# A change to a kernel

A Trainium2 kernel in Tile. Each change is traced through the code before it is run; then its result is given, and at the end why.

## The inputs

The reference program's inputs, by name, type and shape:

~~~text
L0_attn_x: float32 [4, 512, 256]
L0_attn_wq_codes: float32 [256, 2048]
L0_attn_wq_scales: float32 [8, 2048]
L0_attn_bq: float32 [2048]
L0_attn_wk_codes: float32 [256, 2048]
L0_attn_wk_scales: float32 [8, 2048]
L0_attn_bk: float32 [2048]
L0_attn_wv_codes: float32 [256, 2048]
L0_attn_wv_scales: float32 [8, 2048]
L0_attn_bv: float32 [2048]
L0_attn_wo_codes: float32 [2048, 256]
L0_attn_wo_scales: float32 [64, 256]
L0_attn_bo: float32 [256]
L0_ffn_router_w: float32 [64, 256]
L0_ffn_router_bias: float32 [64]
L0_ffn_gate_w: float32 [64, 64, 256]
L0_ffn_up_w: float32 [64, 64, 256]
L0_ffn_down_w: float32 [64, 256, 64]
L0_ffn_sh_gate_w: float32 [2, 256, 256]
L0_ffn_sh_up_w: float32 [2, 256, 256]
L0_ffn_sh_down_w: float32 [2, 256, 256]
~~~

## The kernel

This version passes the check below.

~~~python
from contextlib import ExitStack
from itertools import cycle
import concourse.bass as bass
import concourse.tile as tile
from concourse import mybir
from concourse.masks import make_identity
from concourse._compat import with_exitstack
F32 = mybir.dt.float32
FR = mybir.dt.float32r
BF = mybir.dt.bfloat16
U32 = mybir.dt.uint32
AF = mybir.ActivationFunctionType
ALU = mybir.AluOpType
AX = mybir.AxisListType
PSUM = bass.MemoryType.PSUM
DRAM = bass.MemoryType.DRAM
B, S, D = 4, 512, 256
H, HD = 16, 128
N = B * S
NT = N // 128
TB = S // 128
E, K, F, CAP = 64, 4, 64, 32
G = E // 4
NSLOT = E * CAP
XW = D + 2 * E
NEG = -3.0e38
ISQ = 1.0 / (HD ** 0.5)
EPS = 1e-5
XB, HB, WB, PB, TBUF, SH2, WE1, WE2, NSA = 3, 2, 2, 5, 3, 2, 7, 8, 2
@with_exitstack
def macaron_kernel(ctx, tc, x_in, cqk_in, sqk_in, cvo_in, svo_in, bqkv_in, rows_in, rw_in, gu_in, dn_in, sh_in, out):
    nc = tc.nc
    PE, ACT, DVE, POOL = nc.tensor, nc.scalar, nc.vector, nc.gpsimd
    const = ctx.enter_context(tc.tile_pool(name="const", bufs=1))
    common = ctx.enter_context(tc.tile_pool(name="common", bufs=1))
    psum = ctx.enter_context(tc.tile_pool(name="psum", bufs=1, space=PSUM))
    dram = ctx.enter_context(tc.tile_pool(name="dram", bufs=1, space=DRAM))
    NB = dict(pj=3, s=2, pt=2, av=1)
    def bank(tag):
        t = psum.tile([128, 512], F32, name=tag, tag=tag, bufs=NB[tag])
        return t
    def mm3(o, lh, ll, rh, rl, start, stop):
        PE.matmul(o, lhsT=lh, rhs=rh, start=start, stop=False)
        PE.matmul(o, lhsT=lh, rhs=rl, start=False, stop=False)
        PE.matmul(o, lhsT=ll, rhs=rh, start=False, stop=stop)
    xs = const.tile([128, NT, D], F32)
    xv = x_in.rearrange("b (i p) d -> p (b i) d", p=128)
    for t in range(TB):
        (nc.sync if t % 2 == 0 else nc.scalar).dma_start(xs[:, t, :], xv[:, t, :])
    rw = const.tile([128, 2, E], F32)
    nc.scalar.dma_start(rw, rw_in)
    rbias = const.tile([128, E], F32)
    nc.sync.dma_start(rbias, rows_in[0:1, 0:E].partition_broadcast(128))
    bqkv = const.tile([128, 3, H], F32)
    nc.sync.dma_start(bqkv, bqkv_in)
    obias = const.tile([128, D], F32)
    ident = const.tile([128, 128], F32)
    make_identity(nc, ident)
    mhalf = const.tile([128, TB], F32)
    POOL.memset(mhalf, -0.5)
    trif = const.tile([E, E], F32)
    POOL.memset(trif, 1.0)
    POOL.affine_select(out=trif, in_=trif, pattern=[[1, E]], compare_op=ALU.is_gt, fill=0.0, base=0, channel_multiplier=-1)
    rampr = const.tile([E, S], F32)
    POOL.iota(rampr, pattern=[[-1, S]], base=N, channel_multiplier=0, allow_small_or_imprecise_dtypes=True)
    t4 = const.tile([128, NT], F32)
    POOL.iota(t4, pattern=[[K * 128, NT]], base=0, channel_multiplier=K, allow_small_or_imprecise_dtypes=True)
    before = const.tile([E, E], BF)
    POOL.tensor_copy(before, trif)
    identb = const.tile([128, 128], BF)
    POOL.tensor_copy(identb, ident)
    mask4 = const.tile([128, 4], F32)
    POOL.memset(mask4, 1.0)
    POOL.affine_select(out=mask4, in_=mask4, pattern=[[-32, 4]], compare_op=ALU.is_ge, fill=0.0, base=0, channel_multiplier=1)
    POOL.affine_select(out=mask4, in_=mask4, pattern=[[32, 4]], compare_op=ALU.is_ge, fill=0.0, base=31, channel_multiplier=-1)
    shh = const.tile([128, 3072], FR)
    shl = const.tile([128, 3072], FR)
    xw_d = [dram.tile([N + 1, XW], F32, name=f"xw{f}") for f in range(2)]
    z_d = [dram.tile([N * K, D], F32, name=f"z{f}") for f in range(2)]
    wqk_d = dram.tile([H, 128, 1024], F32)
    wvo_d = dram.tile([H // 2, 2, 128, 1024], F32)
    rt = [dict(cnt=None, top=None) for f in range(2)]
    nx = {}
    def layernorm(b, key, ffn, tag="pj", own=None):
        mv = common.tile([128, TB, 2], F32, name="mv", bufs=2)
        rs = common.tile([128, TB], F32, name="rs", bufs=2)
        rstd = common.tile([128, TB], F32, name="rstd", bufs=2)
        for i in range(TB):
            st = common.tile([128, 6], F32, name="st", bufs=2)
            DVE.bn_stats(st, xs[:, b * TB + i, :])
            DVE.bn_aggr(mv[:, i, :], st)
        DVE.tensor_scalar(rs, mv[:, :, 1], EPS, None, ALU.add)
        POOL.tensor_tensor(rstd, rs, mhalf, ALU.pow)
        yield
        xn = common.tile([128, TB, D], F32, name="xn", bufs=2)
        for i in range(TB):
            DVE.tensor_scalar(xn[:, i, :], xs[:, b * TB + i, :], mv[:, i, 0:1], rstd[:, i:i + 1], ALU.subtract, ALU.mult)
        yield
        xh, xl = [own.tile([128, 2, S], FR, name=nm_ + "o") if own is not None else
                  common.tile([128, 2, S], FR, name=nm_, bufs=XB) for nm_ in ("xh", "xl")]
        xf = common.tile([128, 2, S], F32, name="xf", bufs=1) if ffn else None
        for c in range(2):
            p = bank(tag)
            for i in range(TB):
                PE.transpose(p[:, i * 128:(i + 1) * 128], xn[:, i, c * 128:(c + 1) * 128], ident)
            if ffn:
                ACT.copy(xf[:, c, :], p)
            ACT.copy(xh[:, c, :], p)
            if ffn:
                POOL.tensor_tensor(xl[:, c, :], xf[:, c, :], xh[:, c, :].bitcast(F32), ALU.subtract)
            else:
                DVE.tensor_tensor(xl[:, c, :], p, xh[:, c, :].bitcast(F32), ALU.subtract)
            yield
        nx[key] = (xn, xf, xh, xl)
    def routing(f, b, tag="pj"):
        R = rt[f]
        xn, xf, _, _ = nx[f, b]
        nc.sync.dma_start(
            xw_d[f][b * S:(b + 1) * S, 0:D].rearrange("(i p) d -> p i d", p=128), xn)
        lg = bank(tag)
        lg3 = lg[:, 0:TB * E].rearrange("p (i e) -> p i e", e=E)
        for i in range(TB):
            for c in range(2):
                PE.matmul(lg3[:, i, :], lhsT=xf[:, c, i * 128:(i + 1) * 128], rhs=rw[:, c, :],
                          start=c == 0, stop=c == 1)
        lb = common.tile([128, TB, E], F32, name="lb")
        DVE.tensor_tensor(lb, lg3, rbias[:, None, :].to_broadcast([128, TB, E]), ALU.add)
        mx = common.tile([128, TB], F32, name="mx")
        DVE.tensor_reduce(mx, lg3, AX.X, ALU.max)
        ex = common.tile([128, TB, E], F32, name="ex")
        DVE.tensor_tensor(ex, lg3, mx[:, :, None].to_broadcast([128, TB, E]), ALU.subtract)
        yield
        m8 = common.tile([128, TB, 8], F32, name="m8")
        for i in range(TB):
            DVE.max(m8[:, i, :], lb[:, i, :])
        POOL.memset(m8[:, :, K:8], NEG)
        mr = common.tile([128, TB, E], F32, name="mr")
        for i in range(TB):
            DVE.match_replace(mr[:, i, :], m8[:, i, :], lb[:, i, :], -3.3e38)
        sel = common.tile([128, TB, E], BF, name="sel")
        DVE.tensor_tensor(sel, lb, mr, ALU.not_equal)
        yield
        tp = psum.tile([128, 1024], BF, name="selp", tag=tag, bufs=NB[tag])
        for i in range(TB):
            PE.transpose(tp[0:E, i * 128:(i + 1) * 128], sel[:, i, :], identb)
        wk = common.tile([E, CAP + S], F32, name="wk")
        if R["top"] is None:
            POOL.memset(wk[:, 0:CAP], 0.0)
        else:
            DVE.tensor_copy(wk[:, 0:CAP], R["top"])
        DVE.scalar_tensor_tensor(wk[:, CAP:CAP + S], rampr, float(-b * S), tp[0:E, 0:S], ALU.add, ALU.mult)
        selt = common.tile([E, S], BF, name="selt")
        ACT.copy(selt, tp[0:E, 0:S])
        top = common.tile([E, CAP], F32, name="top", bufs=2)
        for r in range(CAP // 8):
            DVE.max(top[:, 8 * r:8 * r + 8], wk)
            if r < CAP // 8 - 1:
                DVE.match_replace(wk, top[:, 8 * r:8 * r + 8], wk, -1.0)
        R["top"] = top
        yield
        wd = common.tile([128, TB, 2, E], F32, name="wd")
        ACT.activation(ex, ex, AF.Exp)
        DVE.tensor_tensor(ex, ex, sel, ALU.mult)
        sm = common.tile([128, TB], F32, name="sm")
        DVE.tensor_reduce(sm, ex, AX.X, ALU.add)
        rsm = common.tile([128, TB], F32, name="rsm")
        DVE.reciprocal(rsm, sm)
        DVE.scalar_tensor_tensor(wd[:, :, 0, :], ex, 0.5, rsm[:, :, None].to_broadcast([128, TB, E]), ALU.mult, ALU.mult)
        kp = bank(tag)
        kp3 = kp[:, 0:TB * E].rearrange("p (i e) -> p i e", e=E)
        for i in range(TB):
            PE.matmul(kp3[:, i, :], lhsT=selt[:, i * 128:(i + 1) * 128], rhs=before, start=True, stop=True)
        DVE.tensor_tensor(wd[:, :, 1, :], kp3, t4[:, b * TB:(b + 1) * TB, None].to_broadcast([128, TB, E]), ALU.add)
        nc.sync.dma_start(
            xw_d[f][b * S:(b + 1) * S, D:XW].rearrange("(i p) e -> p i e", p=128),
            wd.rearrange("p i u e -> p i (u e)"))
        yield
    HS = S // 2
    def shared_ffn(f, b, tags=("pj",), eng=POOL):
        _, _, xh, xl = nx[f, b]
        tg = cycle(tags)
        for half in range(2):
            ts_ = slice(half * HS, half * HS + HS)
            hh = common.tile([128, 4, HS], FR, name="hh", bufs=HB)
            hl = common.tile([128, 4, HS], FR, name="hl", bufs=HB)
            for fc in range(4):
                gp = bank(next(tg))
                for base in (0, 1):
                    o = gp[:, base * HS:base * HS + HS]
                    for c in range(2):
                        sl = slice(base * 1024 + c * 512 + fc * 128, base * 1024 + c * 512 + fc * 128 + 128)
                        mm3(o, shh[:, sl], shl[:, sl], xh[:, c, ts_], xl[:, c, ts_], c == 0, c == 1)
                sg = common.tile([128, HS], F32, name="sg", bufs=2)
                ACT.activation(sg, gp[:, 0:HS], AF.Silu)
                hf = common.tile([128, HS], F32, name="hf", bufs=2)
                DVE.tensor_tensor(hf, sg, gp[:, HS:2 * HS], ALU.mult)
                ACT.copy(hh[:, fc, :], hf)
                eng.tensor_tensor(hl[:, fc, :], hf, hh[:, fc, :].bitcast(F32), ALU.subtract)
                yield
            op = bank(next(tg))
            for i in range(2):
                for fc in range(4):
                    sl = slice(i * 128, (i + 1) * 128)
                    ws = slice(2048 + fc * 256, 2048 + fc * 256 + 256)
                    mm3(op[:, i * D:i * D + D], hh[:, fc, sl], hl[:, fc, sl], shh[:, ws], shl[:, ws], fc == 0, fc == 3)
            t0 = b * TB + half * 2
            xt = xs[:, t0:t0 + 2, :]
            DVE.scalar_tensor_tensor(xt, op.rearrange("p (i d) -> p i d", i=2), 0.5, xt, ALU.mult, ALU.add)
            yield
    ZR = 512
    def clear(f, pool):
        zero = pool.tile([128, D], F32, name="zero")
        POOL.memset(zero, 0.0)
        for q in range(N * K // ZR):
            nc.sync.dma_start(
                z_d[f][q * ZR:(q + 1) * ZR, :].rearrange("(p r) d -> p r d", p=128),
                zero[:, None, :].to_broadcast([128, ZR // 128, D]))
            yield
    def experts(f, pool, wbufs):
        R = rt[f]
        tp = bank("pt")
        PE.transpose(tp[0:CAP, 0:E], R["top"], ident[0:E, 0:E])
        tki = pool.tile([128, G], U32, name="tki")
        tv = tp[0:CAP, 0:E].rearrange("c (g j) -> c j g", j=4)
        tk = pool.tile([128, G], F32, name="tk")
        for j in range(4):
            DVE.tensor_scalar(tk[32 * j:32 * j + 32, :], tv[:, j, :], 0.0, -1.0, ALU.max, ALU.mult)
        DVE.tensor_scalar(tki, tk, float(N), None, ALU.add)
        scat = []
        T = {}
        yield
        def take(g):
            wgu = pool.tile([128, 2, 4, 2 * F], F32, name="wgu", bufs=wbufs)
            nc.sync.dma_start(wgu, gu_in[g])
            if g % 2 == 0:
                wdn = pool.tile([128, 4, D], F32, name="wdn", bufs=(wbufs + 1) // 2)
                nc.sync.dma_start(wdn, dn_in[g // 2])
                T["dn"] = wdn
            wdn = T["dn"]
            xg = pool.tile([128, XW], F32, name="xg", bufs=6)
            POOL.indirect_dma_start(out=xg, out_offset=None, in_=xw_d[f],
                                    in_offset=bass.IndirectOffsetOnAxis(ap=tki[:, g:g + 1], axis=0))
            T[g] = [wgu, wdn, xg]
        def turn(g):
            xg = T[g][2]
            tp = bank("pt")
            for c in range(2):
                PE.transpose(tp[:, c * 128:(c + 1) * 128], xg[:, c * 128:(c + 1) * 128], ident)
            xgt = pool.tile([128, 2, 128], F32, name="xgt", bufs=3)
            ACT.copy(xgt.rearrange("p c s -> p (c s)"), tp[:, 0:256])
            T[g].append(xgt)
        def widen(g):
            wgu, _, xg, xgt = T[g]
            gu = bank("s")
            for c in range(2):
                for j in range(4):
                    PE.matmul(gu[32 * j:32 * j + 32, 0:2 * F], lhsT=xgt[:, c, 32 * j:32 * j + 32],
                              rhs=wgu[:, c, j, :], start=c == 0, stop=c == 1)
            sg = pool.tile([128, F], F32, name="esg", bufs=2)
            ACT.activation(sg, gu[:, 0:F], AF.Silu)
            if g % 2 == 0:
                T["h", g // 2] = pool.tile([128, 2, F], F32, name="eh", bufs=2)
            hi = DVE.tensor_tensor(T["h", g // 2][:, g % 2, :], sg, gu[:, F:2 * F], ALU.mult).ins
            with tc.issue_after(hi):
                wp = pool.tile([128, 2, 4], F32, name="wp", bufs=2)
                xv_ = xg[:, D:XW].rearrange("p (u e) -> p u e", u=2)[:, :, 4 * g:4 * g + 4]
                DVE.tensor_tensor(wp, xv_, mask4[:, None, :].to_broadcast([128, 2, 4]), ALU.mult)
                wsl = pool.tile([128, 2], F32, name="wsl", bufs=5)
                DVE.tensor_reduce(wsl, wp, AX.X, ALU.add)
                dst = pool.tile([128, 1], U32, name="dst", bufs=5)
                DVE.tensor_copy(dst, wsl[:, 1:2])
            T[g] += [wsl, dst]
        def narrow(g):
            _, wdn, _, _, wsl, dst = T.pop(g)
            hb = slice(64 * (g % 2), 64 * (g % 2) + 64)
            if g % 2 == 0:
                hp = bank("av")
                PE.transpose(hp[:, 0:128], T.pop(("h", g // 2)).rearrange("p u f -> p (u f)"), ident)
                ht = pool.tile([128, 128], F32, name="eht", bufs=2)
                ACT.copy(ht, hp[:, 0:128])
                T["ht"] = ht
            ht = T["ht"]
            yp = bank("pt")
            for j in range(4):
                PE.matmul(yp[32 * j:32 * j + 32, 0:D], lhsT=ht[hb, 32 * j:32 * j + 32], rhs=wdn[hb, j, :],
                          start=True, stop=True)
            ys = pool.tile([128, D], F32, name="ys", bufs=4)
            DVE.tensor_scalar(ys, yp[:, 0:D], wsl[:, 0:1], None, ALU.mult)
            ins = POOL.indirect_dma_start(out=z_d[f], out_offset=bass.IndirectOffsetOnAxis(ap=dst, axis=0),
                                          in_=ys, in_offset=None, bounds_check=N * K - 1, oob_is_err=False).ins
            for p in scat:
                tc.declare_no_dep(ins, p, reason="every result has a row of its own")
            scat.append(ins)
        for g in range(G + 6):
            for lag, fn in ((0, take), (3, turn), (4, widen), (6, narrow)):
                if 0 <= g - lag < G:
                    fn(g - lag)
            yield
    def combine(f, b, pool, tag, bufs, store):
        for i in range(TB):
            t = b * TB + i
            gz = pool.tile([128, K, D], F32, name="gz", tag=tag, bufs=bufs)
            nc.sync.dma_start(gz, z_d[f][t * 128 * K:(t + 1) * 128 * K, :].rearrange("(p k) d -> p k d", k=K))
            for k in range(K):
                DVE.tensor_tensor(xs[:, t, :], xs[:, t, :], gz[:, k, :], ALU.add)
            if store:
                nc.sync.dma_start(out[b, i * 128:(i + 1) * 128, :], xs[:, t, :])
            yield
    st_ = {}
    def product(codes, scales, factor=None):
        wc = wpools[0].tile([128, 512], F32, name="wc", bufs=2)
        nc.sync.dma_start(wc, codes)
        ws = wpools[0].tile([128, 512], F32, name="wsc", bufs=2)
        for q in range(4):
            nc.sync.dma_start(ws[32 * q:32 * q + 32, :], scales[q:q + 1, :].partition_broadcast(32))
        if factor is not None:
            POOL.tensor_scalar(ws[:, 0:256], ws[:, 0:256], factor, None, ALU.mult)
        POOL.tensor_tensor(wc, wc, ws, ALU.mult)
        return wc
    def split(w, hi, lo):
        ACT.copy(hi, w)
        POOL.tensor_tensor(lo, w, hi.bitcast(F32), ALU.subtract)
    def head_weights(b, h):
        wqk = wpools[h % 2].tile([128, 2, 2, 256], FR, name="wqk")
        flat = wqk.rearrange("p m u f -> p (m u f)").bitcast(F32)
        if b == 0:
            wc = product(cqk_in[h], sqk_in[h], ISQ)
            split(wc.rearrange("p (m f) -> p m f", m=2), wqk[:, :, 0, :], wqk[:, :, 1, :])
            nc.sync.dma_start(wqk_d[h], flat)
        else:
            nc.sync.dma_start(flat, wqk_d[h])
        st_[b, h, "w"] = wqk
        st_[b, h, "qk"] = [None, None]
    def pair_weights(b, pr):
        t = []
        for m, name in ((0, "wv"), (1, "wo")):
            w = wpools[pr % 2].tile([128, 2, 2, 256], FR, name=name)
            flat = w.rearrange("p u c f -> p (u c f)").bitcast(F32)
            if b == 0:
                wc = product(cvo_in[pr, m], svo_in[pr, m])
                split(wc, w[:, 0].rearrange("p c f -> p (c f)"), w[:, 1].rearrange("p c f -> p (c f)"))
                nc.sync.dma_start(wvo_d[pr, m], flat)
                if m == 1:
                    st_[pr, "wo"] = wc
            else:
                nc.sync.dma_start(flat, wvo_d[pr, m])
            t.append(w)
        st_[b, pr] = t
    def bias_out(pr):
        wc = st_.pop((pr, "wo"))
        bp = bank("pj")
        for h in range(2):
            bvb = common.tile([128, 128], F32, name="bvb", bufs=2)
            DVE.tensor_copy(bvb, bqkv[:, 2, 2 * pr + h:2 * pr + h + 1].to_broadcast([128, 128]))
            PE.matmul(bp[:, 0:D], lhsT=bvb, rhs=wc[:, h * 256:h * 256 + 256], start=h == 0, stop=h == 1)
        DVE.tensor_tensor(obias, obias, bp[:, 0:D], ALU.add)
    def project_v(b, pr, i2):
        _, _, xh, xl = nx["a", b]
        wv = st_[b, pr][0]
        if i2 == 0:
            st_[b, pr] += [at.tile([128, TB, 256], FR, name=nm_, bufs=2) for nm_ in ("vh", "vl")]
        vh, vl = st_[b, pr][2:4]
        p = bank("pj")
        for i in range(2):
            sl = slice((2 * i2 + i) * 128, (2 * i2 + i + 1) * 128)
            for c in range(2):
                mm3(p[:, i * 256:(i + 1) * 256], xh[:, c, sl], xl[:, c, sl],
                    wv[:, 0, c, :], wv[:, 1, c, :], c == 0, c == 1)
        vs = slice(2 * i2, 2 * i2 + 2)
        p3 = p.rearrange("p (i f) -> p i f", i=2)
        ACT.copy(vh[:, vs, :], p3)
        DVE.tensor_tensor(vl[:, vs, :], p3, vh[:, vs, :].bitcast(F32), ALU.subtract)
    def project_qk(b, h, m, at):
        _, _, xh, xl = nx["a", b]
        wqk = st_[b, h, "w"]
        p = bank("pj")
        for c in range(2):
            cs = slice(c * 128, c * 128 + 128)
            mm3(p, wqk[:, m, 0, cs], wqk[:, m, 1, cs], xh[:, c, :], xl[:, c, :], c == 0, c == 1)
        th = at.tile([128, S], FR, name=f"qkh{m}", bufs=2)
        tl = at.tile([128, S], FR, name=f"qkl{m}", bufs=2)
        bias = bqkv[:, m, h:h + 1]
        ACT.activation(th, p, AF.Identity, bias=bias)
        DVE.scalar_tensor_tensor(tl, p, bias, th.bitcast(F32), ALU.add, ALU.subtract)
        st_[b, h, "qk"][m] = (th, tl)
    def scores(u, j, at):
        b, h, hf_ = u
        (qh, ql), (kh, kl) = st_[b, h, "qk"]
        if j == 0:
            st_[u] = dict(p=[], sums=at.tile([128, 2], F32, name="sums", bufs=4),
                          rec=at.tile([128, 2], F32, name="rec", bufs=4))
        i = 2 * hf_ + j
        sl = slice(i * 128, (i + 1) * 128)
        sp = bank("s")
        mm3(sp, qh[:, sl], ql[:, sl], kh, kl, True, True)
        nm = at.tile([128, 1], F32, name="nm", bufs=4)
        DVE.tensor_reduce(nm, sp, AX.X, ALU.max, negate=True)
        p = at.tile([128, S], F32, name="p", bufs=PB)
        ACT.activation(p, sp, AF.Exp, bias=nm, accum_out=st_[u]["sums"][:, j:j + 1])
        st_[u]["p"].append(p)
    def turn_p(u, j, at):
        t = st_[u]
        pt = bank("pt")
        for c in range(2):
            for i in range(2):
                kc = 2 * j + c
                PE.transpose(pt[:, c * 256 + i * 128:c * 256 + (i + 1) * 128],
                             t["p"][i][:, kc * 128:(kc + 1) * 128], ident)
        th = at.tile([128, 2, 256], FR, name="pth", bufs=TBUF)
        tl = at.tile([128, 2, 256], FR, name="ptl", bufs=TBUF)
        pt3 = pt.rearrange("p (c q) -> p c q", c=2)
        ACT.copy(th, pt3)
        DVE.tensor_tensor(tl, pt3, th.bitcast(F32), ALU.subtract)
        t["pt", j] = (th, tl)
        if j == 1:
            DVE.reciprocal(t["rec"], t["sums"])
    def attend(u, j, at):
        b, h, hf_ = u
        t = st_[u]
        hs = slice((h % 2) * 128, (h % 2) * 128 + 128)
        _, _, vh, vl = st_[b, h // 2]
        th, tl = t["pt", j]
        if j == 0:
            t["av"] = bank("av")[:, 0:256]
        for c in range(2):
            kc = 2 * j + c
            mm3(t["av"], vh[:, kc, hs], vl[:, kc, hs], th[:, c, :], tl[:, c, :], kc == 0, kc == TB - 1)
        if j == 1:
            ah = at.tile([128, 256], FR, name="ah", bufs=2)
            al = at.tile([128, 256], FR, name="al", bufs=2)
            ACT.copy(ah, t["av"])
            DVE.tensor_tensor(al, t["av"], ah.bitcast(F32), ALU.subtract)
            t["a"] = (ah, al)
    def project_out(u, j):
        b, h, hf_ = u
        t = st_[u]
        ah, al = t["a"]
        wo = st_[b, h // 2][1]
        sl = slice(j * 128, (j + 1) * 128)
        op = bank("pj")[:, 0:D]
        mm3(op, ah[:, sl], al[:, sl], wo[:, 0, h % 2, :], wo[:, 1, h % 2, :], True, True)
        xt = xs[:, b * TB + 2 * hf_ + j, :]
        DVE.scalar_tensor_tensor(xt, op, t["rec"][:, j:j + 1], xt, ALU.mult, ALU.add)
        if j == 1:
            del st_[u]
    def chain(*gens):
        for g_ in gens:
            yield from g_
    def run(*gens):
        for g_ in gens:
            for _ in g_:
                pass
    def out_bias(b):
        xb = xs[:, b * TB:(b + 1) * TB, :]
        DVE.tensor_tensor(xb, xb, obias[:, None, :].to_broadcast([128, TB, D]), ALU.add)
        yield
    def lazy(fn, *args):
        yield from fn(*args)
    def weave(*gens):
        todo = sorted((((k + 0.5) / n, q) for q, (_, n) in enumerate(gens) for k in range(n)))
        for _, q in todo:
            next(gens[q][0], None)
            yield
        for g_, _ in gens:
            yield from g_
    c0 = ExitStack()
    wpools = [c0.enter_context(tc.tile_pool(name="weights0", bufs=1))]
    c1 = ExitStack()
    p1 = c1.enter_context(tc.tile_pool(name="ffn1", bufs=1))
    zrow = p1.tile([1, XW], F32, name="zrow", tag="xg", bufs=6)
    POOL.memset(zrow[:, 0:D + E], 0.0)
    POOL.memset(zrow[:, D + E:XW], float(N * K))
    shf = []
    for m in range(3):
        t = p1.tile([128, 1024], F32, name="shf", tag="wgu", bufs=WE1)
        nc.sync.dma_start(t, sh_in[:, m * 1024:(m + 1) * 1024])
        shf.append(t)
        if m == 0:
            nc.sync.dma_start(xs[:, TB:2 * TB, :], xv[:, TB:2 * TB, :])
    for b in range(2, B):
        nc.sync.dma_start(xs[:, b * TB:(b + 1) * TB, :], xv[:, b * TB:(b + 1) * TB, :])
    nc.sync.dma_start(obias, rows_in[0:1, E:E + D].partition_broadcast(128))
    for f in range(2):
        nc.sync.dma_start(xw_d[f][N:N + 1, :], zrow)
    def split_shared():
        for m in range(3):
            ms = slice(m * 1024, (m + 1) * 1024)
            ACT.copy(shh[:, ms], shf[m])
            POOL.tensor_tensor(shl[:, ms], shf[m], shh[:, ms].bitcast(F32), ALU.subtract)
            yield
    run(layernorm(0, (0, 0), True, "pt"))
    POOL.tensor_scalar(bqkv[:, 0, :], bqkv[:, 0, :], ISQ, None, ALU.mult)
    lns = chain(*[lazy(layernorm, b, (0, b), True, "pt", p1 if b == 3 else None) for b in range(1, B)])
    run(weave((lns, 4 * (B - 1)), (routing(0, 0, "s"), 4), (split_shared(), 3)))
    main = chain(*[lazy(routing, 0, b, "s") for b in range(1, B)])
    run(weave((main, 4 * (B - 1)), (chain(*[lazy(shared_ffn, 0, b, ("pj", "av", "pj")) for b in range(NSA)]), 10 * NSA),
              (clear(0, p1), 16)))
    run(weave((experts(0, p1, WE1), G + 7), (chain(*[lazy(shared_ffn, 0, b, ("pj",), DVE) for b in range(NSA, B - 1)]), 10 * (B - 1 - NSA))))
    run(combine(0, 0, p1, "wgu", WE1, False))
    head_weights(0, 0)
    pair_weights(0, 0)
    run(layernorm(0, ("a", 0), False, "pt"))
    run(shared_ffn(0, B - 1, ("pj",)))
    c1.close()
    wpools.append(c0.enter_context(tc.tile_pool(name="weights1", bufs=1)))
    c2 = ExitStack()
    at = c2.enter_context(tc.tile_pool(name="attn", bufs=1))
    heads = [(b, h) for b in range(B) for h in range(H)]
    bg = []
    def nsteps(first, last, gen, steps):
        bg.append([first, last, gen, steps, 0])
    for b in range(B):
        nsteps(max(16 * b, 16) - 1, max(16 * b, 16), lazy(out_bias, b), 1)
    nsteps(0, 9, chain(*[lazy(combine, 0, b, common, "gz", 1, False) for b in range(1, B)]), 12)
    nsteps(20, 30, lazy(clear, 1, at), 16)
    for b in range(1, B):
        nsteps(16 * b - 6, 16 * b - 3, lazy(layernorm, b, ("a", b), False), 4)
    for b in range(B - 1):
        e0 = 16 * (b + 1) + 2
        gens = [lazy(layernorm, b, (1, b), True), lazy(routing, 1, b)]
        n = 8
        if b < SH2:
            gens.append(lazy(shared_ffn, 1, b))
            n += 10
        nsteps(e0, e0 + 12, chain(*gens), n)
    def advance(it, frac):
        for e in bg:
            first, last, gen, steps, done = e
            if it < first:
                continue
            want = steps + 1 if it >= last else int((it + frac - first) / (last - first) * steps)
            while e[4] < want:
                e[4] += 1
                try:
                    next(gen)
                except StopIteration:
                    e[4] = 10 ** 9
    L = len(heads)
    units = [(b, h, q) for b, h in heads for q in range(2)]
    def ahead(n, s_):
        if n >= L:
            return
        b, h = heads[n]
        if s_ == 0:
            if n > 0:
                head_weights(b, h)
                if h % 2 == 0:
                    pair_weights(b, h // 2)
        if h % 2 == 0:
            if s_ < 2:
                project_qk(b, h, s_, at)
            else:
                project_v(b, h // 2, s_ - 2)
        elif s_ % 2 == 0:
            project_qk(b, h, s_ // 2, at)
        if b == 0 and h % 2 == 1 and s_ == 1:
            bias_out(h // 2)
    for s_ in range(4):
        ahead(0, s_)
    M = len(units)
    with tc.manual_schedule(engines={mybir.EngineType.PE}):
        for n in range(M + 3):
            for j in range(2):
                if n < M:
                    scores(units[n], j, at)
                if 0 <= n - 1 < M:
                    turn_p(units[n - 1], j, at)
                ahead(n // 2 + 1, 2 * (n % 2) + j)
                q = n - 1 if j == 1 else n - 2
                if 0 <= q < M:
                    attend(units[q], 1 - j, at)
                q = n - 2 if j == 1 else n - 3
                if 0 <= q < M:
                    project_out(units[q], 1 - j)
                advance(n // 2, (2 * (n % 2) + j) / 4)
    for e in bg:
        run(e[2])
    c2.close()
    c0.close()
    with ExitStack() as c3:
        p3 = c3.enter_context(tc.tile_pool(name="ffn2", bufs=1))
        run(layernorm(B - 1, (1, B - 1), True, "pt"), routing(1, B - 1, "s"))
        run(experts(1, p3, WE2))
        for b in range(SH2, B):
            run(shared_ffn(1, b, ("pj",)))
        for b in range(B):
            run(combine(1, b, p3, "wgu", WE2, True))
def kernel(**inputs):
    import numpy as np
    import concourse.bacc as bacc
    from concourse.bass_utils import run_bass_kernel_spmd
    a = {k: np.asarray(v) for k, v in inputs.items()}
    def heads(w):
        return w.reshape(2, -1, 8, 2, 128).transpose(2, 1, 3, 0, 4).reshape(8, -1, 512)
    def pairs(w):
        return w.reshape(2, -1, 8, 256).transpose(2, 1, 0, 3).reshape(8, -1, 512)
    def rows2(w):
        return w.reshape(8, 2, -1, 256).transpose(0, 2, 1, 3).reshape(8, -1, 512)
    def both(x, y):
        return np.stack([x, y], axis=1)
    def by_head(x, y):
        t = both(x, y)
        t = t.reshape(8, 2, -1, 2, 256).transpose(0, 3, 2, 1, 4)
        return t.reshape(16, -1, 512)
    qk = [by_head(*[heads(a[f"L0_attn_w{m}_{k}"]) for m in "qk"]) for k in ("codes", "scales")]
    vo = [both(pairs(a[f"L0_attn_wv_{k}"]), rows2(a[f"L0_attn_wo_{k}"])) for k in ("codes", "scales")]
    bq = np.stack([a[f"L0_attn_b{m}"].reshape(H, HD).T for m in "qkv"], axis=1)
    rows = np.concatenate([a["L0_ffn_router_bias"], a["L0_attn_bo"]])[None, :]
    rw = a["L0_ffn_router_w"].T.reshape(2, 128, E).transpose(1, 0, 2)
    gu = np.stack([a["L0_ffn_gate_w"], a["L0_ffn_up_w"]], axis=1)
    gu = gu.reshape(G, 4, 2, F, 2, 128).transpose(0, 5, 4, 1, 2, 3).reshape(G, 128, 2, 4, 2 * F)
    dn = a["L0_ffn_down_w"].reshape(G // 2, 2, 4, D, F).transpose(0, 1, 4, 2, 3).reshape(G // 2, 128, 4, D)
    def dmaj(w):
        return w.reshape(512, D).T.reshape(2, 128, 512).transpose(1, 0, 2).reshape(128, 1024)
    shd = a["L0_ffn_sh_down_w"].transpose(0, 2, 1).reshape(4, 128, D).transpose(1, 0, 2).reshape(128, 1024)
    sh = np.concatenate([dmaj(a["L0_ffn_sh_gate_w"]), dmaj(a["L0_ffn_sh_up_w"]), shd], axis=1)
    arrays = dict(
        x=a["L0_attn_x"],
        cqk=qk[0], sqk=qk[1], cvo=vo[0], svo=vo[1],
        bqkv=bq, rows=rows, rw=rw, gu=gu, dn=dn, sh=sh,
    )
    nc = bacc.Bacc("TRN2", target_bir_lowering=False, num_devices=1)
    ins, args = {}, []
    for name, v in arrays.items():
        v = np.ascontiguousarray(v)
        ins[f"in_{name}"] = v
        args.append(nc.dram_tensor(f"in_{name}", v.shape, mybir.dt.from_np(v.dtype), kind="ExternalInput").ap())
    args.append(nc.dram_tensor("out_0", (B, S, D), F32, kind="ExternalOutput").ap())
    with tile.TileContext(nc) as tc:
        macaron_kernel(tc, *args)
    r = run_bass_kernel_spmd(nc, [ins], core_ids=[0])
    return r.results[0]["out_0"]
~~~

## The check

Each version is built for the chip and then run in the instruction-level simulator with its race detector on. The run must end, and the outputs must be finite and agree with the reference within bounds. A version can fail by a data race, a semaphore race, a deadlock, NaN or inf, wrong values, a read of memory that it has not written, or a refusal by the build. The simulator fills memory that was never written with NaN and refuses most reads of bytes that still belong to an earlier tile. Tile gives a tile its slot at its first write; tiles of one tag take their slots in the order in which the code first writes them, while other ready work may be reordered; a deadlock over slots is found when the kernel is built. The race detector takes semaphore waits and drains, with what follows from them, as order. Queue order serves between TensorE's matmuls and transposes, except in the row-tile case below; on another engine it does not order a compute instruction's write after an earlier compute instruction's read, whatever the distance. It also counts as data races, when nothing orders them, two engines on one PSUM bank and 32-partition quadrant, reads included; two matmuls from different row tiles of one tiling mode into one bank and quadrant; and two Pool instructions in which different Q7 cores both read or both write the same 16 partitions, the cores being counted from each operand's start partition. A wait on an engine's compute instruction covers its earlier compute instructions. Most reads of SBUF or PSUM bytes last written under another tensor's name are refused, padding included.

## Change 1, to the kernel above

~~~diff
--- before.py
+++ after.py
@@ -58,15 +58,19 @@
     make_identity(nc, ident)
     mhalf = const.tile([128, TB], F32)
     POOL.memset(mhalf, -0.5)
-    trif = const.tile([E, E], F32)
-    POOL.memset(trif, 1.0)
-    POOL.affine_select(out=trif, in_=trif, pattern=[[1, E]], compare_op=ALU.is_gt, fill=0.0, base=0, channel_multiplier=-1)
-    rampr = const.tile([E, S], F32)
-    POOL.iota(rampr, pattern=[[-1, S]], base=N, channel_multiplier=0, allow_small_or_imprecise_dtypes=True)
+    rampr = const.tile([128, S // 2], F32)
+    for h in range(2):
+        POOL.iota(rampr[E * h:E * h + E, :], pattern=[[-1, S // 2]], base=N - h * S // 2, channel_multiplier=0,
+                  allow_small_or_imprecise_dtypes=True)
     t4 = const.tile([128, NT], F32)
     POOL.iota(t4, pattern=[[K * 128, NT]], base=0, channel_multiplier=K, allow_small_or_imprecise_dtypes=True)
-    before = const.tile([E, E], BF)
-    POOL.tensor_copy(before, trif)
+    bef = const.tile([128, E], F32)
+    POOL.memset(bef, 1.0)
+    for h in range(2):
+        POOL.affine_select(out=bef[E * h:E * h + E, :], in_=bef[E * h:E * h + E, :], pattern=[[1, E]],
+                           compare_op=ALU.is_gt, fill=0.0, base=0, channel_multiplier=-1)
+    before = const.tile([128, E], BF)
+    POOL.tensor_copy(before, bef)
     identb = const.tile([128, 128], BF)
     POOL.tensor_copy(identb, ident)
     mask4 = const.tile([128, 4], F32)
@@ -91,10 +95,12 @@
             DVE.bn_aggr(mv[:, i, :], st)
         DVE.tensor_scalar(rs, mv[:, :, 1], EPS, None, ALU.add)
         POOL.tensor_tensor(rstd, rs, mhalf, ALU.pow)
+        nmr = common.tile([128, TB], F32, name="nmr", bufs=2)
+        DVE.scalar_tensor_tensor(nmr, mv[:, :, 0], -1.0, rstd, ALU.mult, ALU.mult)
         yield
         xn = common.tile([128, TB, D], F32, name="xn", bufs=2)
         for i in range(TB):
-            DVE.tensor_scalar(xn[:, i, :], xs[:, b * TB + i, :], mv[:, i, 0:1], rstd[:, i:i + 1], ALU.subtract, ALU.mult)
+            ACT.activation(xn[:, i, :], xs[:, b * TB + i, :], AF.Identity, bias=nmr[:, i:i + 1], scale=rstd[:, i:i + 1])
         yield
         xh, xl = [own.tile([128, 2, S], FR, name=nm_ + "o") if own is not None else
                   common.tile([128, 2, S], FR, name=nm_, bufs=XB) for nm_ in ("xh", "xl")]
@@ -137,21 +143,22 @@
         mr = common.tile([128, TB, E], F32, name="mr")
         for i in range(TB):
             DVE.match_replace(mr[:, i, :], m8[:, i, :], lb[:, i, :], -3.3e38)
-        sel = common.tile([128, TB, E], BF, name="sel")
-        DVE.tensor_tensor(sel, lb, mr, ALU.not_equal)
+        sel = common.tile([128, 2, 2, E], BF, name="sel")
+        halves = "p (h j) e -> p j h e"
+        DVE.tensor_tensor(sel, lb.rearrange(halves, h=2), mr.rearrange(halves, h=2), ALU.not_equal)
         yield
         tp = psum.tile([128, 1024], BF, name="selp", tag=tag, bufs=NB[tag])
-        for i in range(TB):
-            PE.transpose(tp[0:E, i * 128:(i + 1) * 128], sel[:, i, :], identb)
-        wk = common.tile([E, CAP + S], F32, name="wk")
+        for j in range(2):
+            PE.transpose(tp[:, j * 128:(j + 1) * 128], sel[:, j].rearrange("p h e -> p (h e)"), identb)
+        wk = common.tile([128, CAP + S // 2], F32, name="wk")
         if R["top"] is None:
             POOL.memset(wk[:, 0:CAP], 0.0)
         else:
             DVE.tensor_copy(wk[:, 0:CAP], R["top"])
-        DVE.scalar_tensor_tensor(wk[:, CAP:CAP + S], rampr, float(-b * S), tp[0:E, 0:S], ALU.add, ALU.mult)
-        selt = common.tile([E, S], BF, name="selt")
-        ACT.copy(selt, tp[0:E, 0:S])
-        top = common.tile([E, CAP], F32, name="top", bufs=2)
+        DVE.scalar_tensor_tensor(wk[:, CAP:], rampr, float(-b * S), tp[:, 0:S // 2], ALU.add, ALU.mult)
+        selt = common.tile([128, S // 2], BF, name="selt")
+        ACT.copy(selt, tp[:, 0:S // 2])
+        top = common.tile([128, CAP], F32, name="top", bufs=2)
         for r in range(CAP // 8):
             DVE.max(top[:, 8 * r:8 * r + 8], wk)
             if r < CAP // 8 - 1:
@@ -160,16 +167,18 @@
         yield
         wd = common.tile([128, TB, 2, E], F32, name="wd")
         ACT.activation(ex, ex, AF.Exp)
-        DVE.tensor_tensor(ex, ex, sel, ALU.mult)
+        POOL.tensor_tensor(ex.rearrange(halves, h=2), ex.rearrange(halves, h=2), sel, ALU.mult)
         sm = common.tile([128, TB], F32, name="sm")
         DVE.tensor_reduce(sm, ex, AX.X, ALU.add)
         rsm = common.tile([128, TB], F32, name="rsm")
         DVE.reciprocal(rsm, sm)
-        DVE.scalar_tensor_tensor(wd[:, :, 0, :], ex, 0.5, rsm[:, :, None].to_broadcast([128, TB, E]), ALU.mult, ALU.mult)
+        DVE.tensor_scalar(rsm, rsm, 0.5, None, ALU.mult)
+        POOL.tensor_tensor(wd[:, :, 0, :], ex, rsm[:, :, None].to_broadcast([128, TB, E]), ALU.mult)
         kp = bank(tag)
         kp3 = kp[:, 0:TB * E].rearrange("p (i e) -> p i e", e=E)
         for i in range(TB):
-            PE.matmul(kp3[:, i, :], lhsT=selt[:, i * 128:(i + 1) * 128], rhs=before, start=True, stop=True)
+            hs, j = slice(i // 2 * E, i // 2 * E + E), i % 2
+            PE.matmul(kp3[:, i, :], lhsT=selt[hs, j * 128:(j + 1) * 128], rhs=before[hs, :], start=True, stop=True)
         DVE.tensor_tensor(wd[:, :, 1, :], kp3, t4[:, b * TB:(b + 1) * TB, None].to_broadcast([128, TB, E]), ALU.add)
         nc.sync.dma_start(
             xw_d[f][b * S:(b + 1) * S, D:XW].rearrange("(i p) e -> p i e", p=128),
@@ -219,7 +228,17 @@
     def experts(f, pool, wbufs):
         R = rt[f]
         tp = bank("pt")
-        PE.transpose(tp[0:CAP, 0:E], R["top"], ident[0:E, 0:E])
+        PE.matmul(tp[0:E, 0:CAP], lhsT=ident[:, E:2 * E], rhs=R["top"], start=True, stop=True)
+        both = pool.tile([E, 2 * CAP], F32, name="both")
+        DVE.tensor_copy(both[:, 0:CAP], R["top"][0:E, :])
+        DVE.tensor_copy(both[:, CAP:], tp[0:E, 0:CAP])
+        first = pool.tile([E, CAP], F32, name="first")
+        for r in range(CAP // 8):
+            DVE.max(first[:, 8 * r:8 * r + 8], both)
+            if r < CAP // 8 - 1:
+                DVE.match_replace(both, first[:, 8 * r:8 * r + 8], both, -1.0)
+        tp = bank("pt")
+        PE.transpose(tp[0:CAP, 0:E], first, ident[0:E, 0:E])
         tki = pool.tile([128, G], U32, name="tki")
         tv = tp[0:CAP, 0:E].rearrange("c (g j) -> c j g", j=4)
         tk = pool.tile([128, G], F32, name="tk")
~~~

### Trace

1. Hunks in order.
- Constants: `trif` goes. `rampr` becomes [128, 256], written in two partition halves. `bef` [128, 64] F32 and `before` [128, 64] BF hold the triangle twice.
- `layernorm`: new tag `nmr` (bufs=2). `xn` is written by ACT with pointer `bias` and `scale`.
- `routing`, selection: `sel` becomes [128, j, h, E]. Two full transposes write `tp[:, 0:256]`. `wk` is [128, 288], `selt` [128, 256], `top` [128, 32].
- `routing`, weights: two multiplies move to POOL and `rsm` is halved on DVE. The four matmuls into the bank `kp` now slice `selt[hs, ...]` and `before[hs, :]`.
- `experts`: one matmul into a `pt` bank, new tiles `both` and `first`, and a second `pt` bank for the transpose.

2. Constants. Does each value match the token it stands for?
- `N - h * S // 2` parses as N − ((h·512)//2), so the base is 2048 for h=0 and 1792 for h=1. Then `rampr[64h+e, c]` = 2048 − 256h − c.
- Start partitions are 0 and 64, with 64 partitions each. Input and output of each `affine_select` start on the same partition, so within one instruction each core keeps its own 16 partitions.
- Counted from the start partition, core 0 writes `bef[64:80]` in the h=1 select, while core 4 wrote it in the `memset`. Both accesses are to one tile and dependent, so Tile tracks the pair. Whether it emits a wait for a same-engine pair is not in the printed lines.
- Whether the channel index restarts at partition 64 decides the h=1 triangle. The Trainium skill does not say. If it did not restart, e − p > 0 would never hold for p ≥ 64 and the ranks would be zero. This remains open, and it is a late fault at worst.

3. `layernorm`. `nmr` = (mean · −1) · rstd, and the activation computes scale·x + bias = rstd·x − mean·rstd, which is the normalised value up to rounding. `nmr` is written whole by DVE before the `yield` and read after it. Both pointers are F32 [128,1] in SBUF, the form `project_qk` already gives `bias`. With bufs=2, the slot of batch b is released by the four activations of the same generator, so no cycle over slots arises.

4. `sel` layout. `"p (h j) e -> p j h e"` puts tile i = 2h + j at `sel[:, j, h, :]`.
- Transpose j takes 128 contiguous columns (h e) and gives output partition 64h + e, columns j·128 + p.
- The token in the batch is (2h + j)·128 + p = 256h + c, where c = j·128 + p.
- `wk[64h+e, 32+c]` = (2048 − 256h − c − 512b)·sel = (N − token)·sel. For b=0, h=0, c=0 this is 2048. For b=3, h=1, c=255 it is 2048 − 256 − 255 − 1536 = 1, which is token 2047.
- All 128 partitions × 256 columns of `tp` are written before `wk` and `selt` read them. The BF outputs are unit-step, even-length and word-aligned.
- DVE and ACT both read bank `tp` within one tile, a pair of two engines that Tile serialises.

5. `top`. Each row keeps the 32 largest of its 32 carried values and 256 new ones. The true top 32 of expert e lies in the union of rows e and 64+e, so the split loses nothing provided the merge takes both.

6. POOL multiplies. `ex`, `sel`, `wd` and `rsm` are SBUF tiles starting at partition 0, so POOL touches no PSUM and each core stays on its own partitions. `ex.rearrange(halves)` pairs index (j, h) with `sel[:, j, h]`. The weight ex · (0.5 · 1/sum) equals the old product. The printed lines do not settle whether the builder accepts three free dimensions with mixed F32/BF inputs on POOL, and no finding rests on it.

7. The matmuls into `kp`. The line is `PE.matmul(kp3[:, i, :], lhsT=selt[hs, j * 128:(j + 1) * 128], rhs=before[hs, :], start=True, stop=True)`. `kp` is one [128, 512] F32 tile, which is one bank.

| i | operand partitions | j | output partitions | output columns |
|---|---|---|---|---|
| 0 | 0:64 | 0 | 0–127 | 0:64 |
| 1 | 0:64 | 1 | 0–127 | 64:128 |
| 2 | 64:128 | 0 | 0–127 | 128:192 |
| 3 | 64:128 | 1 | 0–127 | 192:256 |

The values are right: tile i = 2h + j contracts over the experts of half h.

The Trainium skill, "TensorE: Matmul & The Clock Gate", states that the row of a tile position follows the partition where the operands start. Trips 0 and 1 are therefore row tile 0 and trips 2 and 3 row tile 64, all with K=64 and M=128, one tiling mode. Before the change all four started at partition 0.

The Trainium skill, "PSUM — Partial Sum Buffer", states that different row tiles may not access one bank at the same time, that software must synchronise them, and that disjoint columns do not help.

Does anything order i=1 before i=2? They are adjacent on TensorE. Both read only `selt` and `before`, whose waits were met by i=0. Their output columns are disjoint, so no data dependency links them. Tile gives two TensorE instructions queue order only, and the check excludes queue order across row tiles. All four quadrants of the bank are shared, so the pair is unordered.

8. Does `narrow`, which also uses rows 0:64 and 64:128 through `hb`, contradict this? There `yp = bank("pt")` is a new tile for each g, and the four matmuls into one `yp` share one `hb`. Live tiles never share a bank, and a slot is reused only after its release behind the DVE read `ys`. In `routing` both row tiles write the same live tile, so the finding of step 7 stands.

9. `experts`.
- `lhsT=ident[:, 64:128]` is K=128, M=64, and `rhs` is `top` [128, 32]. The output is out[m, n] = top[64+m, n], exact for integers up to 2048.
- `both[:, 0:32]` comes from `top[0:64]` and `both[:, 32:64]` from `tp[0:64, 0:32]`, so all of it is written before `max` reads it.
- Four rounds fill `first`. Nonzero values are distinct, and the `max` with 0.0 on `tk` clamps any −1.
- The first `tp` is read once and released, and tag `pt` has 2 slots.
- Added SBUF is 384 bytes per partition per pool. Against that, `rampr` and `wk` shrink by 1 KiB each and `selt` by 512 bytes.

10. Weighing. The unordered pair of step 7 is present on every schedule. It is met in the first `routing(0, 0, "s")`, long before any output is compared. Open points include the channel index of step 2, a late fault at worst, and operand acceptance in step 6, for which no printed rule gives a refusal. A build-time check of the row tiles is possible but not shown. The forecast is a data race: matmuls i=1 and i=2, from row tiles 0 and 64, write bank `kp` with nothing but queue order between them.

Verdict before the run: it fails with a data race (chance of passing: 5 in 100).

### Result

The version failed with a data race.

~~~text
PsumBankConflict: PSUM bank conflict (core 0): PE WRITE(s_356) and the earlier PE WRITE(s_356) both use PSUM bank 2, partitions 0-31, and nothing orders them: the earlier instruction is PE instruction #79 and engine PE is only synchronized with PE instructions through #58. PSUM collision: two Tensor Engine matmuls from different row tiles (stationary operands at SBUF partitions 0 and 64, tiling mode 64x128) write the same PSUM bank quadrant (partitions 0-127 and 0-127) without ordering. The PE array runs different row tiles of one tiling mode concurrently; on trn2 this is NRT error 1004 (PSUM_COLLISION) at 4 or more fp32 columns per matmul and silently wrong sums at 1-2 columns.
Prior Instruction I-358 :  PE Matmult out=[dt.float32@s_356_set+64:[[512, 128], [1, 64]]] in=[dt.bfloat16@before_94_set:[[64, 64], [1, 64]], dt.bfloat16@selt_300_set+128:[[256, 64], [1, 128]]] start_tensor_calc=True stop_tensor_calc=True tile_size=(64, 128) tile_position=(0, 0) ldweights=False 
Current Instruction I-359 :  PE Matmult out=[dt.float32@s_356_set+128:[[512, 128], [1, 64]]] in=[dt.bfloat16@before_94_set+4096:[[64, 64], [1, 64]], dt.bfloat16@selt_300_set+16384:[[256, 64], [1, 128]]] start_tensor_calc=True stop_tensor_calc=True tile_size=(64, 128) tile_position=(64, 0) ldweights=False 
~~~

## Trying a fix

Step 7 found it: I-358 is trip 1 (row tile 0, column 64), I-359 trip 2 (row tile 64, column 128), both in `s_356`, bank 2; PE has synchronized only through #58, before #79. Each half needs its own PSUM tile; `narrow` already separates its halves.

~~~diff
--- before.py
+++ after.py
@@ -175,10 +175,12 @@
         DVE.tensor_scalar(rsm, rsm, 0.5, None, ALU.mult)
         POOL.tensor_tensor(wd[:, :, 0, :], ex, rsm[:, :, None].to_broadcast([128, TB, E]), ALU.mult)
-        kp = bank(tag)
-        kp3 = kp[:, 0:TB * E].rearrange("p (i e) -> p i e", e=E)
-        for i in range(TB):
-            hs, j = slice(i // 2 * E, i // 2 * E + E), i % 2
-            PE.matmul(kp3[:, i, :], lhsT=selt[hs, j * 128:(j + 1) * 128], rhs=before[hs, :], start=True, stop=True)
-        DVE.tensor_tensor(wd[:, :, 1, :], kp3, t4[:, b * TB:(b + 1) * TB, None].to_broadcast([128, TB, E]), ALU.add)
+        for h in range(2):
+            hs = slice(h * E, h * E + E)
+            kp = bank(tag)
+            kp3 = kp[:, 0:2 * E].rearrange("p (j e) -> p j e", e=E)
+            for j in range(2):
+                PE.matmul(kp3[:, j, :], lhsT=selt[hs, j * 128:(j + 1) * 128], rhs=before[hs, :], start=True, stop=True)
+            t0 = b * TB + 2 * h
+            DVE.tensor_tensor(wd[:, 2 * h:2 * h + 2, 1, :], kp3, t4[:, t0:t0 + 2, None].to_broadcast([128, 2, E]), ALU.add)
         nc.sync.dma_start(
             xw_d[f][b * S:(b + 1) * S, D:XW].rearrange("(i p) e -> p i e", p=128),
~~~

Each `kp` now receives matmuls from one row tile. Two live tiles never share a bank, and a reused slot waits for the DVE read. The tags have 2 or 3 slots, and each half's read depends only on its own two matmuls and `wd`, so no slot cycle is expected. Columns 0:128 are all written before the read. The remaining risk is a later fault hidden so far, notably the triangle's channel index at partition 64. Chance of passing: 84 in 100.

The patched version passed the check.

The pass confirms that giving each half its own `kp` tile removes the unordered pair and leaves the values within bounds; the patched version was not run on a chip. It cures the fault. It gives up the one shared bank and the one DVE add, now two banks and two adds. Two corrections: "needs its own PSUM tile" is too strong, since a wait would serve; "only on its own two matmuls and `wd`" omits `t4`.

## Why change 1 failed

The rule, in the message and on the PSUM page that step 7 cites, is that different row tiles of one tiling mode may not write one bank and quadrant together, and software must order them. Before the change all four matmuls started at partition 0, one row tile, where queue order serves.

A chip would be harmed: that page measured error 1004 from 4 fp32 columns per matmul, and these write 64 (this kernel not run there).

The trace in hindsight. Step 7 decided it: its table gives the operand partitions of i=1 and i=2, and the text below the table names their row tiles. Step 10's "first `routing(0, 0, "s")`" is likely: the message names `s_356`, not the batch.

Settled doubts: the build accepted the POOL operands of step 6 and made no refusal over row tiles. The channel index of step 2 restarts at partition 64 in the simulator, since the patched version keeps the `bef` select with `base=0` and `channel_multiplier=-1` and its values agree; on a chip, not run. Step 7's "values are right" rested on that open point. Step 2's Pool wait rested on builder behaviour that is not printed; the check of the patched version reported no race there.

To carry over. When a change makes matmul operands start at different SBUF partitions (0 and 64 here), list each matmul's row tile against the PSUM tile it writes. Two row tiles of one tiling mode writing one bank and quadrant must be ordered, as by a wait, or kept apart, here in separate banks; disjoint columns are not enough.
